# A change to a kernel

A Trainium2 kernel in Tile for eight cores. Each change is traced through the code before it is run; then its result is given, and at the end why.

## The inputs

From the reference program:

~~~python
kernel_name = 'mk_adaln_ffn_d1_seqx_r4_2280d0'
~~~

The reference program's inputs, by name, type and shape, before any split over the cores:

~~~text
x: bfloat16 [64, 64, 512]
cond_2048: bfloat16 [64, 512]
L0_cond_coupling: bfloat16 [512, 512]
L0_cond_bias: bfloat16 [512]
L0_ffn_gate_w: bfloat16 [8, 512]
L0_ffn_gate_bias: bfloat16 [8]
L0_ffn_shared_gw: bfloat16 [1408, 512]
L0_ffn_shared_dw: bfloat16 [512, 704]
L0_ffn_up_w: bfloat16 [8, 704, 512]
L0_ffn_down_w: bfloat16 [8, 512, 352]
~~~

## The kernel

This version passes the check below.

~~~python
import numpy as np
import concourse.bass as bass
from concourse import mybir
from concourse.masks import make_identity
F32 = mybir.dt.float32
BF = mybir.dt.bfloat16
U32 = mybir.dt.uint32
AF = mybir.ActivationFunctionType
OP = mybir.AluOpType
ET = mybir.EngineType
H, EPS, ALPHA, BETA, CL = 0.01, 0.08, 0.7, 0.8, 20.0
SHIFT = ALPHA / BETA
T = 64
GROUPS = [16, 16, 16, 12, 4]
ALL = [list(range(8))]
CS = [H / 2, H / 2, H, H / 6]
def linear_forms():
    e = np.eye(6)
    d, p, q, q2, q3, q4 = e
    a1, a2 = H / 2 * EPS, H * EPS
    p2 = p + a1 * (q - BETA * p)
    p3 = p + a1 * (q2 - BETA * p2)
    p4 = p + a2 * (q3 - BETA * p3)
    g1 = H / 2 * (d - p)
    d2 = q + H / 2 * (d - p2)
    d3 = q + H * (d - p3)
    en = (q2 + 2 * q3 - q) / 3 + H / 6 * (d - p4)
    pn = (p2 + 2 * p3 + p4 - p) / 3 + a2 / 6 * (q4 - BETA * p4)
    return np.stack([g1, d2, d3, en, pn])
LF = linear_forms()
U0 = LF[1, 1] / LF[1, 2]
UI = [U0, LF[0, 1], LF[1, 1], LF[2, 1]]
UO = UI[1:] + UI[:1]
KU = [-CS[s] / 3 * UI[s] ** 3 / UO[s] for s in range(4)]
KV = [k * UI[s] / UO[s] for s, k in enumerate([CS[0] + 1.0, CS[1], CS[2], CS[3] + 1.0 / 3])]
QCL = CL / abs(U0)
TB = [(0, 4), (4, 12), (12, 28), (28, 44), (44, 64)]
def input_shard_spec():
    c = ("core_a", "core_b", "hbm")
    return {"x": (c, None, None), "cond_2048": (c, None)}
class Tasks:
    def __init__(self):
        self.q = {"pe": [], "act": [], "dve": [], "pool": []}
        self.now = 0
    def add(self, eng, cost, fn, deps=(), after=()):
        t = {"cost": cost, "fn": fn, "deps": list(deps), "after": list(after), "at": None}
        self.q[eng].append(t)
        return t
    def ready(self, t):
        return all(d["at"] is not None and d["at"] < self.now for d in t["deps"]) and all(d["at"] is not None for d in t["after"])
    def run(self, eng, budget):
        Q = self.q[eng]
        i = 0
        while i < min(len(Q), 12):
            if Q[i]["cost"] <= budget and self.ready(Q[i]):
                t = Q.pop(i)
                t["fn"]()
                t["at"] = self.now
                budget -= t["cost"]
                i = 0
            else:
                i += 1
    def flush(self):
        while any(self.q.values()):
            self.now += 1
            for e in ("pe", "act", "dve", "pool"):
                self.run(e, 2000)
def kernel(tc, ins, outs):
    nc = tc.nc
    V, S, G, PE = nc.vector, nc.scalar, nc.gpsimd, nc.tensor
    x, cond, out = ins["x"], ins["cond_2048"], outs[0]
    with tc.sbuf_pool(name="const", bufs=1) as cp, tc.sbuf_pool(name="wk", bufs=3) as wk, \
         tc.sbuf_pool(name="fw", bufs=4) as fw, tc.sbuf_pool(name="grp", bufs=2) as gp, \
         tc.psum_pool(name="ps", bufs=1) as pp, tc.psum_pool(name="gu", bufs=3) as pgu, \
         tc.psum_pool(name="acc", bufs=1) as pacc, tc.psum_pool(name="misc", bufs=1) as pm:
        warm = cp.tile([128, 1], F32, name="warm")
        V.memset(warm[:], 0.0)
        S.activation(warm[:], warm[:], AF.Tanh)
        cb = cp.tile([8, 512], BF, name="cb")
        nc.gpsimd.dma_start(out=cb[:], in_=cond[:, :])
        bb = cp.tile([4, 128], BF, name="bb")
        nc.gpsimd.dma_start(out=bb[:], in_=ins["L0_cond_bias"].rearrange("(a b) -> a b", b=128))
        CT = cp.tile([128, 4, 512], BF, name="CT")
        nc.sync.dma_start_transpose(out=CT[:], in_=ins["L0_cond_coupling"][:, :])
        XT = cp.tile([128, 4, 512], BF, name="XT")
        nc.sync.dma_start_transpose(out=XT[:], in_=x[:, :, :].rearrange("b t n -> (b t) n"))
        gwb = cp.tile([8, 512], BF, name="gwb")
        nc.gpsimd.dma_start(out=gwb[:], in_=ins["L0_ffn_gate_w"][:, :])
        gbias = cp.tile([128, 8], BF, name="gbias")
        nc.gpsimd.dma_start(out=gbias[:], in_=ins["L0_ffn_gate_bias"].rearrange("(o e) -> o e", o=1).to_broadcast([128, 8]))
        SGT = cp.tile([128, 4, 1408], BF, name="SGT")
        nc.sync.dma_start_transpose(out=SGT[:], in_=ins["L0_ffn_shared_gw"][:, :])
        SDT = cp.tile([128, 6, 512], BF, name="SDT")
        for j in range(5):
            nc.sync.dma_start_transpose(out=SDT[:, j:j + 1, :], in_=ins["L0_ffn_shared_dw"][:, j * 128:j * 128 + 128])
        UPT = [cp.tile([128, 4, 704], BF, name=f"UPT{e}") for e in range(8)]
        DNT = [cp.tile([128, 3, 512], BF, name=f"DNT{e}") for e in range(8)]
        for e in range(8):
            nc.sync.dma_start_transpose(out=UPT[e][:], in_=ins["L0_ffn_up_w"][e, :, :])
            for j in range(2):
                nc.sync.dma_start_transpose(out=DNT[e][:, j:j + 1, :], in_=ins["L0_ffn_down_w"][e, :, j * 128:j * 128 + 128])
        identf = cp.tile([128, 128], F32, name="identf")
        make_identity(nc, identf[:])
        rag = cp.tile([128, 8, 4, 96], BF, name="rag")
        for e in range(8):
            nc.gpsimd.dma_start(out=rag[:, e, :, :], in_=ins["L0_ffn_down_w"][e, :, 256:352].rearrange("(a p) h -> p a h", p=128))
        rags = cp.tile([128, 4, 64], BF, name="rags")
        nc.gpsimd.dma_start(out=rags[:], in_=ins["L0_ffn_shared_dw"][:, 640:704].rearrange("(a p) h -> p a h", p=128))
        Q3 = [cp.tile([128, 4, 8, 4], F32, name=f"Q3_{i}") for i in range(6)]
        for t_ in Q3:
            V.memset(t_[:, :, :, 0], 0.0)
        DL = [cp.tile([128, 4, 32, 4], F32, name=f"DL{i}") for i in range(2)]
        for t_ in DL:
            for s in range(4):
                for c, v in enumerate((KU[s], 0.0, KV[s])):
                    V.memset(t_[:, s, :, c], float(v))
        cbf = cp.tile([8, 512], F32, name="cbf")
        V.tensor_copy(cbf[:], cb[:])
        bbf = cp.tile([4, 128], F32, name="bbf")
        V.tensor_copy(bbf[:], bb[:])
        mps = pm.tile([128, 512], F32, name="mps")
        for k in range(4):
            PE.transpose(mps[:, k * 8:k * 8 + 8], cbf[:, k * 128:(k + 1) * 128], identf[:8, :8])
        PE.transpose(mps[:, 32:36], bbf[:, :], identf[:4, :4])
        qraw0 = cp.tile([128, 4, 8], F32, name="qraw0")
        V.tensor_scalar(qraw0[:], mps[:, 0:32].rearrange("p (a b) -> p a b", a=4), float(1 / U0), 0.0, OP.mult, OP.add)
        for c in range(3):
            V.tensor_copy(Q3[0][:, :, :, c + 1], qraw0[:])
        p0 = cp.tile([128, 32], F32, name="p0")
        V.tensor_scalar(p0[:], mps[:, 0:32], -SHIFT, None, OP.add)
        RD = [float(LF[s, 0] / LF[s, 1]) for s in range(4)]
        bs = cp.tile([128, 4, 4], F32, name="bs")
        for s in range(4):
            V.tensor_scalar(bs[:, s, :], mps[:, 32:36], -SHIFT, RD[s], OP.add, OP.mult)
        DDt = [cp.tile([128, hi - lo, 4, 32], F32, name=f"DD{lo}") for lo, hi in TB]
        def dd_op(eng, blk, s, k):
            lo, hi = TB[blk]
            dst = DDt[blk][:, :, s, k * 8:k * 8 + 8].rearrange("p t b -> p b t")
            src = XT[:, k, :].rearrange("p (b t) -> p b t", t=T)[:, :, lo:hi]
            if eng is V:
                V.tensor_scalar(dst, src, RD[s], bs[:, s, k:k + 1], OP.mult, OP.add)
            else:
                S.activation(dst, src, AF.Identity, bias=bs[:, s, k:k + 1], scale=RD[s])
        for s in range(4):
            for k in range(4):
                dd_op(V, 0, s, k)
        identb = cp.tile([128, 128], BF, name="identb")
        V.tensor_copy(identb[:], identf[:])
        gwf = cp.tile([8, 512], F32, name="gwf")
        V.tensor_copy(gwf[:], gwb[:])
        gbf = cp.tile([128, 8], F32, name="gbf")
        V.tensor_copy(gbf[:], gbias[:])
        for k in range(4):
            PE.transpose(mps[:, 64 + k * 8:72 + k * 8], gwf[:, k * 128:(k + 1) * 128], identf[:8, :8])
        GWT = cp.tile([128, 4, 8], F32, name="GWT")
        V.tensor_copy(GWT[:], mps[:, 64:96].rearrange("p (a b) -> p a b", a=4))
        iota8i = cp.tile([128, 8], mybir.dt.int32, name="iota8i")
        G.iota(iota8i[:], pattern=[[1, 8]], base=0, channel_multiplier=0)
        iota8 = cp.tile([128, 8], F32, name="iota8")
        V.tensor_copy(iota8[:], iota8i[:])
        every_out = out[:, :, :].rearrange("(r b) t n -> t b r n", b=8)
        TK = Tasks()
        def weight_tasks():
            for e in range(9):
                psr = {}
                w = 96 if e < 8 else 64
                def tr(e=e, psr=psr, w=w):
                    psr["t"] = pm.tile([128, 512], BF, name="mps")
                    for a in range(4):
                        src = rag[:, e, a, :] if e < 8 else rags[:, a, :]
                        PE.transpose(psr["t"][:w, a * 128:(a + 1) * 128], src, identb[:])
                def ev(lo, e=e, psr=psr, w=w):
                    dst = DNT[e][:w, 2, lo:lo + 256] if e < 8 else SDT[:w, 5, lo:lo + 256]
                    S.activation(dst, psr["t"][:w, lo:lo + 256], AF.Copy)
                a_ = TK.add("pe", 250, tr, [prev_ev] if e else [])
                TK.add("act", 310, lambda f=ev: f(0), [a_])
                prev_ev = TK.add("act", 310, lambda f=ev: f(256), [a_])
            return prev_ev
        def ffn(t0, ts, QF):
            n = ts * 8
            L = {}
            xn = gp.tile([128, 512], BF, name="xn")
            for i in range(ts):
                nc.sync.dma_start(out=xn[i * 8:i * 8 + 8, :], in_=x[:, t0 + i, :])
            QB = gp.tile([128, 4, 128], BF, name="QB")
            for c in range(2):
                tqb = TK.add("act", 310, lambda c=c: S.activation(QB[:, 2 * c:2 * c + 2, :n], QF[:, 2 * c:2 * c + 2, :n], AF.Copy))
            def tl(nm, shape, dt=F32):
                L[nm] = gp.tile(shape, dt, name=nm)
                return L[nm]
            def gate():
                L["lg"] = pm.tile([128, 512], F32, name="mps")
                for k in range(4):
                    PE.matmul(L["lg"][:n, 0:8], QF[:, k, :n], GWT[:, k, :], start=(k == 0), stop=(k == 3))
            def gact():
                S.activation(tl("lt", [128, 8])[:n], L["lg"][:n, 0:8], AF.Tanh, scale=0.5)
                S.activation(tl("ls", [128, 8])[:n], L["lg"][:n, 0:8], AF.Silu)
                S.activation(tl("lg_", [128, 8])[:n], L["lg"][:n, 0:8], AF.Copy)
            steps = [
                ("pool", lambda: G.tensor_scalar(tl("lm", [128, 8])[:n], L["lg_"][:n], -1.0, 0.0, OP.min, OP.add)),
                ("pool", lambda: G.tensor_scalar(tl("mk", [128, 8])[:n], L["lg_"][:n], -1.0, 0.0, OP.is_lt, OP.add)),
                ("pool", lambda: G.tensor_scalar(tl("s1", [128, 8])[:n], L["lt"][:n], 0.5, 0.5, OP.mult, OP.add)),
                ("dve", lambda: V.reciprocal(tl("lr", [128, 8])[:n], L["lm"][:n])),
                ("pool", lambda: G.tensor_tensor(tl("s2", [128, 8])[:n], L["ls"][:n], L["lr"][:n], OP.mult)),
                ("pool", lambda: G.tensor_tensor(tl("s3", [128, 8])[:n], L["s2"][:n], L["s1"][:n], OP.subtract)),
                ("pool", lambda: G.tensor_tensor(tl("s4", [128, 8])[:n], L["s3"][:n], L["mk"][:n], OP.mult)),
                ("pool", lambda: G.tensor_tensor(tl("sc", [128, 8])[:n], L["s4"][:n], L["s1"][:n], OP.add)),
                ("pool", lambda: G.tensor_tensor(tl("sb", [128, 8])[:n], L["sc"][:n], gbf[:n], OP.add)),
                ("dve", lambda: V.max(tl("mx", [128, 8])[:n], L["sb"][:n])),
                ("dve", lambda: V.max_index(tl("mi", [128, 8], U32)[:n], L["mx"][:n], L["sb"][:n])),
                ("dve", lambda: V.tensor_copy(tl("mif", [128, 2])[:n], L["mi"][:n, 0:2])),
                ("dve", lambda: V.scalar_tensor_tensor(tl("o1", [128, 8])[:n], iota8[:n], L["mif"][:n, 0:1], L["sc"][:n], OP.is_equal, OP.mult)),
                ("dve", lambda: V.scalar_tensor_tensor(tl("o2", [128, 8])[:n], iota8[:n], L["mif"][:n, 1:2], L["sc"][:n], OP.is_equal, OP.mult)),
                ("pool", lambda: G.tensor_tensor(tl("ws", [128, 8])[:n], L["o1"][:n], L["o2"][:n], OP.add)),
                ("dve", lambda: V.reduce_sum(tl("wsum", [128, 1])[:n], L["ws"][:n], axis=mybir.AxisListType.X)),
                ("dve", lambda: V.reciprocal(tl("wr", [128, 1])[:n], L["wsum"][:n])),
                ("dve", lambda: V.tensor_scalar(tl("we", [128, 8], BF)[:n], L["ws"][:n], L["wr"][:n, 0:1], None, OP.mult)),
            ]
            tg0 = TK.add("pe", 400, gate, [tqb] + ([self_prev["misc"]] if self_prev["misc"] else []))
            tga = TK.add("act", 300, gact, [tg0])
            jobs = []
            for j in range(6):
                w = 128 if j < 5 else 64
                jobs.append((SGT, 704 + j * 128, j * 128, w, SDT[:w, j, :], None))
            for e in range(8):
                for j in range(3):
                    w = 128 if j < 2 else 96
                    jobs.append((UPT[e], j * 128, 352 + j * 128, w, DNT[e][:w, j, :], e))
            nj = len(jobs)
            st = [dict() for _ in jobs]
            dn_t = []
            def down_task(i, W, w, dn, e):
                def down():
                    if i == 0:
                        L["acc"] = pacc.tile([128, 512], F32, name="acc")
                    if i == 0:
                        PE.matmul(L["acc"][:n, :], identb[:n, :n], xn[:n, :], start=True, stop=False)
                    PE.matmul(L["acc"][:n, :], st[i]["h"][:w, :n], dn, start=False, stop=(i == nj - 1))
                deps = [st[i]["th"]]
                if i == 0 and self_prev["acc"]:
                    deps.append(self_prev["acc"])
                st[i]["td"] = TK.add("pe", 264, down, deps, [st[i - 1]["td"]] if i else [])
            rt = {}
            def routing():
                prev, peng = tga, "act"
                for eng, f in steps:
                    t_ = TK.add(eng, 75 if eng == "dve" else 150, f, [prev] if eng != peng else [], [prev] if eng == peng else [])
                    prev, peng = t_, eng
                tl("WE", [128, 8, 128], BF)
                tcp = prev
                for hf in range(2):
                    def wmm(hf=hf):
                        L["wps"] = pm.tile([128, 512], F32, name="mps")
                        for e in range(4):
                            ee = hf * 4 + e
                            PE.matmul(L["wps"][:, e * 128:e * 128 + n], L["we"][:n, ee:ee + 1].to_broadcast([n, 128]), identb[:n, :n], start=True, stop=True)
                    tm_ = TK.add("pe", 220, wmm, [tcp])
                    for e2 in range(2):
                        def wcp(hf=hf, e2=e2):
                            S.activation(L["WE"][:, hf * 4 + e2 * 2:hf * 4 + e2 * 2 + 2, :n],
                                         L["wps"][:].rearrange("p (a b) -> p a b", a=4)[:, e2 * 2:e2 * 2 + 2, :n], AF.Copy)
                        tcp = TK.add("act", 310, wcp, [tm_])
                self_prev["misc"] = tcp
                rt["tWE"] = tcp
            LAG = 3
            for i, (W, go, uo, w, dn, e) in enumerate(jobs):
                if i == 2:
                    routing()
                d0 = [tqb]
                hist = self_prev["h"]
                if len(hist) >= 3:
                    d0.append(hist[-3])
                def mmp(hf, k0, i=i, W=W, os=(go, uo), w=w):
                    if hf == 0 and k0 == 0:
                        st[i]["gu"] = pgu.tile([128, 2, 128], F32, name="gu")
                    o = os[hf]
                    for k in range(k0, k0 + 2):
                        PE.matmul(st[i]["gu"][:w, hf, :n], W[:, k, o:o + w], QB[:, k, :n], start=(k == 0), stop=(k == 3))
                t2 = None
                for hf in range(2):
                    for k0 in (0, 2):
                        t2 = TK.add("pe", 132, lambda hf=hf, k0=k0, f=mmp: f(hf, k0), d0, [t2] if t2 else ([self_prev["gu"]] if self_prev["gu"] else []))
                self_prev["gu"] = t2
                def act(i=i, w=w):
                    st[i]["sg"] = fw.tile([128, 128], BF, name="sg")
                    S.activation(st[i]["sg"][:w, :n], st[i]["gu"][:w, 0, :n], AF.Silu)
                t3 = TK.add("act", 160, act, [t2])
                def hmul(lo, hi, i=i, w=w):
                    if lo == 0:
                        st[i]["h"] = fw.tile([128, 128], BF, name="h")
                    V.tensor_tensor(st[i]["h"][:w, lo:hi], st[i]["sg"][:w, lo:hi], st[i]["gu"][:w, 1, lo:hi], OP.mult)
                hs, h2s = self_prev["hc"], self_prev["h2c"]
                t4 = TK.add("dve", 200, lambda f=hmul: f(0, n), [t3], [hs[-4]()] if len(hs) >= 4 else [])
                self_prev["h"].append(t4)
                st[i]["th"] = t4
                if e is not None:
                    def wmul(i=i, w=w, e=e):
                        h2 = fw.tile([128, 128], BF, name="h2")
                        G.tensor_tensor(h2[:w, :n], st[i]["h"][:w, :n], L["WE"][:w, e, :n], OP.mult)
                        st[i]["h"] = h2
                    st[i]["th"] = tw = TK.add("pool", 383, wmul, [t4, rt["tWE"]], [h2s[-4]()] if len(h2s) >= 4 else [])
                    h2s.append(lambda i=i: st[i]["td"])
                    hs.append(lambda tw=tw: tw)
                else:
                    hs.append(lambda i=i: st[i]["td"])
                if i >= LAG:
                    down_task(i - LAG, *[jobs[i - LAG][a] for a in (0, 3, 4, 5)])
            for i in range(nj - LAG, nj):
                down_task(i, *[jobs[i][a] for a in (0, 3, 4, 5)])
            last = st[nj - 1]["td"]
            res = tl("res", [128, 512], BF)
            for c in range(2):
                lastd = TK.add("act", 270, lambda c=c: S.activation(res[:n, c * 256:(c + 1) * 256], L["acc"][:n, c * 256:(c + 1) * 256], AF.Copy), [last])
            self_prev["acc"] = lastd
            def send():
                every = gp.tile([128, 8, 512], BF, name="every")
                with tc.collective(replica_groups=ALL, shared_outs=[every[:n]], sems=1) as cc:
                    (recv,) = cc.sems
                    inc = cc.remote_dma_broadcast_einops(every[:n], res[:n], remote_sem=recv, repeat="R p f -> S p R f")
                    cc.wait_inc(recv, inc, acquire=[every[:n]])
                for i in range(ts):
                    nc.sync.dma_start(out=every_out[t0 + i], in_=every[i * 8:i * 8 + 8, :, :])
            TK.add("pool", 300, send, [lastd])
        self_prev = {"misc": None, "acc": None, "h": [], "gu": None, "hc": [], "h2c": []}
        CH = [(0, 1), (1, 2), (2, 4)]
        with tc.manual_schedule(engines={ET.PE, ET.Activation, ET.DVE, ET.Pool}):
            ddt = {b_: [TK.add("act", 300 if b_ > 1 else 250, lambda b_=b_, s=s, k=k: dd_op(S, b_, s, k)) for s in range(4) for k in range(4)] for b_ in (1, 2)}
            self_prev["misc"] = weight_tasks()
            ddt.update({b_: [TK.add("act", 310, lambda b_=b_, s=s, k=k: dd_op(S, b_, s, k)) for s in range(4) for k in range(4)] for b_ in (3, 4)})
            def sc(nm, src, c):
                t_ = wk.tile([128, 32], F32, name=nm)
                S.activation(t_[:], src, AF.Copy, scale=float(c))
                return t_
            def add(nm, a, b):
                t_ = wk.tile([128, 32], F32, name=nm)
                G.tensor_tensor(t_[:], a, b, OP.add)
                return t_
            def vec(q3_):
                return q3_[:, :, :, 1].rearrange("p a b -> p (a b)")
            def drive(t):
                b_ = [i for i, (lo, hi) in enumerate(TB) if lo <= t < hi][0]
                return DDt[b_][:, t - TB[b_][0], :, :]
            def first_d(t, p):
                if t < T:
                    for b_, lst in ddt.items():
                        if TB[b_][0] == t:
                            for k_ in lst:
                                if k_["at"] is None:
                                    TK.q["act"].remove(k_)
                                    k_["fn"]()
                                    k_["at"] = TK.now
                    G.tensor_tensor(DL[t % 2][:, 0, :, 3], p[:], drive(t)[:, 0, :], OP.add)
            q3 = Q3[0]
            qi = 1
            p = p0
            thsrc = qraw0
            t0 = 0
            first_d(0, p0)
            for ts in GROUPS:
                QF = gp.tile([128, 4, 128], F32, name="QF", bufs=3)
                for t in range(t0, t0 + ts):
                    D = DL[t % 2]
                    for s in range(4):
                        TK.now += 1
                        th = []
                        for lo, hi in CH:
                            th_ = wk.tile([128, hi - lo, 8], BF, name=f"th{lo}")
                            src = thsrc[:, lo:hi, :] if s == 0 else q3[:, lo:hi, :, 1]
                            S.activation(th_[:], src, AF.Tanh, scale=float(UI[s]))
                            th += [th_[:, i, :] for i in range(hi - lo)]
                        qv = vec(q3)
                        if s == 0:
                            qbase = q3
                            pD = wk.tile([128, 3, 32], F32, name="pD")
                            G.tensor_tensor(pD[:], p[:].unsqueeze(1).to_broadcast([128, 3, 32]), drive(t)[:, 1:4, :], OP.add)
                            G.tensor_tensor(D[:, 1, :, 3], pD[:, 0, :], qv, OP.add)
                            pc = sc("pc", p[:], LF[4, 1])
                            aq3 = sc("aq3", qv, LF[2, 2] * U0 / UI[3])
                            cq = sc("cq", qv, LF[4, 2] * U0)
                            g4 = sc("g4", pD[:, 2, :], LF[3, 1] / U0)
                            aq4 = sc("aq4", qv, LF[3, 2])
                        elif s == 1:
                            x1 = sc("x1", qv, LF[2, 3] * UI[1] / UI[3])
                            x2 = sc("x2", qv, LF[3, 3] * UI[1] / U0)
                            x3 = sc("x3", qv, LF[4, 3] * UI[1])
                            if t > 0:
                                S.activation(QFp[:, :, qcol:qcol + 8], qbase[:, :, :, 1], AF.Copy, scale=float(U0))
                        elif s == 2:
                            y1 = sc("y1", qv, LF[3, 4] * UI[2] / U0)
                            y2 = sc("y2", qv, LF[4, 4] * UI[2])
                        TK.run("act", (0, 170, 400, 630)[s])
                        As = wk.tile([128, 4, 8, 4], F32, name="As")
                        Af, qf = (a.rearrange("p a b c -> p (a b c)") for a in (As[:], q3[:]))
                        dfl = D[:, s, :, :].rearrange("p a b -> p (a b)")
                        for lo in (0, 64):
                            V.tensor_tensor_scan(Af[:, lo:lo + 64], qf[:, lo:lo + 64], dfl[:, lo:lo + 64], 0.0, OP.mult, OP.add)
                            if s == 3 and lo == 0:
                                pa = wk.tile([128, 32], F32, name="pa")
                                V.scalar_tensor_tensor(pa[:], qv, float(LF[4, 5] * UI[3]), P2[:], OP.mult, OP.add)
                        if s == 3:
                            p = wk.tile([128, 32], F32, name="pn")
                            V.tensor_scalar(p[:], pa[:], CL - SHIFT, -CL - SHIFT, OP.min, OP.max)
                        TK.run("dve", (0, 205, 205, 0)[s])
                        if s == 1:
                            t3 = add("t3", pD[:, 1, :], aq3[:])
                            e0 = add("e0", g4[:], aq4[:])
                            P0 = add("P0", pc[:], cq[:])
                            G.tensor_tensor(D[:, 2, :, 3], t3[:], x1[:], OP.add)
                            e1 = add("e1", e0[:], x2[:])
                            P1 = add("P1", P0[:], x3[:])
                        elif s == 2:
                            G.tensor_tensor(D[:, 3, :, 3], e1[:], y1[:], OP.add)
                            P2 = add("P2", P1[:], y2[:])
                            TK.run("pool", 410)
                        elif s == 3:
                            TK.run("pool", 500)
                            first_d(t + 1, p)
                        icw = [pp.tile([128, 4, hi - lo, 8], F32, name=f"ic{lo}") for lo, hi in CH]
                        ic = [a[:, 0, :, :] for a in icw]
                        def dst(m):
                            return icw[m][:, :, 0, :] if m < 2 else icw[2][:, :, m - 2, :]
                        def mm(m, k):
                            PE.matmul(dst(m), CT[:, k, m * 128:(m + 1) * 128], th[k].unsqueeze(1).to_broadcast([128, 4, 8]), start=(k == 0 and m != 3), stop=(k == 3), skip_group_check=True)
                        for k in range(2):
                            for m in range(4):
                                mm(m, k)
                        for m in range(4):
                            for k in (2, 3):
                                mm(m, k)
                        TK.run("pe", 490)
                        if s < 3:
                            qn = Q3[qi % 6]
                            qi += 1
                            for i, (lo, hi) in enumerate(CH):
                                w = (hi - lo) * 8
                                icf = ic[i].rearrange("p a b -> p (a b)")
                                V.scalar_tensor_tensor(qn[:, lo:hi, :, 1:4].rearrange("p a b c -> p (a b) c"),
                                                       icf.unsqueeze(2).to_broadcast([128, w, 3]), float(CS[s] / UO[s]),
                                                       As[:, lo:hi, :, 3].rearrange("p a b -> p (a b)").unsqueeze(2).to_broadcast([128, w, 3]), OP.mult, OP.add)
                            q3 = qn
                        else:
                            qraw = wk.tile([128, 4, 8], F32, name="qraw")
                            for i, (lo, hi) in enumerate(CH):
                                V.scalar_tensor_tensor(qraw[:, lo:hi, :], ic[i], float(CS[s] / UO[s]), As[:, lo:hi, :, 3], OP.mult, OP.add)
                            qn = Q3[qi % 6]
                            qi += 1
                            for lo, hi in ((0, 2), (2, 4)):
                                V.tensor_scalar(qn[:, lo:hi, :, 1:4].rearrange("p a b c -> p (a b) c"),
                                                qraw[:, lo:hi, :].rearrange("p a b -> p (a b)").unsqueeze(2).to_broadcast([128, 16, 3]), float(QCL), -float(QCL), OP.min, OP.max)
                            q3 = qn
                            thsrc = qraw
                            QFp, qcol = QF, (t - t0) * 8
                if t == T - 1:
                    S.activation(QFp[:, :, qcol:qcol + 8], q3[:, :, :, 1], AF.Copy, scale=float(U0))
                TK.now += 1
                print("TASKS", t0, {k: (len(v), sum(a["cost"] for a in v)) for k, v in TK.q.items()}, flush=True)
                pend = (t0, ts, QF)
                t0 += ts
                if t == T - 1:
                    ffn(*pend)
                else:
                    ffn(*pend)
            TK.flush()
~~~

## The check

Each version is built for the chip and then run in the instruction-level simulator with its race detector on. The run must end, and the outputs must be finite and agree with the reference within bounds. A version can fail by a data race, a semaphore race, a deadlock, NaN or inf, wrong values, a read of memory that it has not written, or a refusal by the build. The simulator fills memory that was never written with NaN and refuses most reads of bytes that still belong to an earlier tile. Tile gives a tile its slot at its first write; tiles of one tag take their slots in the order in which the code first writes them, while other ready work may be reordered; a deadlock over slots is found when the kernel is built. The race detector takes semaphore waits and drains, with what follows from them, as order. Queue order serves between TensorE's matmuls and transposes, except in the row-tile case below; on another engine it does not order a compute instruction's write after an earlier compute instruction's read, whatever the distance. It also counts as data races, when nothing orders them, two engines on one PSUM bank and 32-partition quadrant, reads included; two matmuls from different row tiles of one tiling mode into one bank and quadrant; and two Pool instructions in which different Q7 cores both read or both write the same 16 partitions, the cores being counted from each operand's start partition. A wait on an engine's compute instruction covers its earlier compute instructions. Most reads of SBUF or PSUM bytes last written under another tensor's name are refused, padding included.

## Change 1, to the kernel above

~~~diff
--- before.py
+++ after.py
@@ -11,7 +11,7 @@
 H, EPS, ALPHA, BETA, CL = 0.01, 0.08, 0.7, 0.8, 20.0
 SHIFT = ALPHA / BETA
 T = 64
-GROUPS = [16, 16, 16, 12, 4]
+GROUPS = [16, 15, 14, 11, 8]
 ALL = [list(range(8))]
 CS = [H / 2, H / 2, H, H / 6]
 def linear_forms():
@@ -64,7 +64,7 @@
         while any(self.q.values()):
             self.now += 1
             for e in ("pe", "act", "dve", "pool"):
-                self.run(e, 2000)
+                self.run(e, 700)
 def kernel(tc, ins, outs):
     nc = tc.nc
     V, S, G, PE = nc.vector, nc.scalar, nc.gpsimd, nc.tensor
@@ -91,21 +91,18 @@
         SGT = cp.tile([128, 4, 1408], BF, name="SGT")
         nc.sync.dma_start_transpose(out=SGT[:], in_=ins["L0_ffn_shared_gw"][:, :])
         SDT = cp.tile([128, 6, 512], BF, name="SDT")
-        for j in range(5):
-            nc.sync.dma_start_transpose(out=SDT[:, j:j + 1, :], in_=ins["L0_ffn_shared_dw"][:, j * 128:j * 128 + 128])
+        for j in range(6):
+            c0 = min(j * 128, 576)
+            nc.sync.dma_start_transpose(out=SDT[:, j:j + 1, :], in_=ins["L0_ffn_shared_dw"][:, c0:c0 + 128])
         UPT = [cp.tile([128, 4, 704], BF, name=f"UPT{e}") for e in range(8)]
         DNT = [cp.tile([128, 3, 512], BF, name=f"DNT{e}") for e in range(8)]
         for e in range(8):
             nc.sync.dma_start_transpose(out=UPT[e][:], in_=ins["L0_ffn_up_w"][e, :, :])
-            for j in range(2):
-                nc.sync.dma_start_transpose(out=DNT[e][:, j:j + 1, :], in_=ins["L0_ffn_down_w"][e, :, j * 128:j * 128 + 128])
+            for j in range(3):
+                c0 = min(j * 128, 224)
+                nc.sync.dma_start_transpose(out=DNT[e][:, j:j + 1, :], in_=ins["L0_ffn_down_w"][e, :, c0:c0 + 128])
         identf = cp.tile([128, 128], F32, name="identf")
         make_identity(nc, identf[:])
-        rag = cp.tile([128, 8, 4, 96], BF, name="rag")
-        for e in range(8):
-            nc.gpsimd.dma_start(out=rag[:, e, :, :], in_=ins["L0_ffn_down_w"][e, :, 256:352].rearrange("(a p) h -> p a h", p=128))
-        rags = cp.tile([128, 4, 64], BF, name="rags")
-        nc.gpsimd.dma_start(out=rags[:], in_=ins["L0_ffn_shared_dw"][:, 640:704].rearrange("(a p) h -> p a h", p=128))
         Q3 = [cp.tile([128, 4, 8, 4], F32, name=f"Q3_{i}") for i in range(6)]
         for t_ in Q3:
             V.memset(t_[:, :, :, 0], 0.0)
@@ -158,24 +155,11 @@
         G.iota(iota8i[:], pattern=[[1, 8]], base=0, channel_multiplier=0)
         iota8 = cp.tile([128, 8], F32, name="iota8")
         V.tensor_copy(iota8[:], iota8i[:])
+        G.memset(SDT[0:64, 5, :], 0.0)
+        for e in range(8):
+            G.memset(DNT[e][0:32, 2, :], 0.0)
         every_out = out[:, :, :].rearrange("(r b) t n -> t b r n", b=8)
         TK = Tasks()
-        def weight_tasks():
-            for e in range(9):
-                psr = {}
-                w = 96 if e < 8 else 64
-                def tr(e=e, psr=psr, w=w):
-                    psr["t"] = pm.tile([128, 512], BF, name="mps")
-                    for a in range(4):
-                        src = rag[:, e, a, :] if e < 8 else rags[:, a, :]
-                        PE.transpose(psr["t"][:w, a * 128:(a + 1) * 128], src, identb[:])
-                def ev(lo, e=e, psr=psr, w=w):
-                    dst = DNT[e][:w, 2, lo:lo + 256] if e < 8 else SDT[:w, 5, lo:lo + 256]
-                    S.activation(dst, psr["t"][:w, lo:lo + 256], AF.Copy)
-                a_ = TK.add("pe", 250, tr, [prev_ev] if e else [])
-                TK.add("act", 310, lambda f=ev: f(0), [a_])
-                prev_ev = TK.add("act", 310, lambda f=ev: f(256), [a_])
-            return prev_ev
         def ffn(t0, ts, QF):
             n = ts * 8
             L = {}
@@ -220,22 +204,21 @@
             tga = TK.add("act", 300, gact, [tg0])
             jobs = []
             for j in range(6):
-                w = 128 if j < 5 else 64
-                jobs.append((SGT, 704 + j * 128, j * 128, w, SDT[:w, j, :], None))
+                o = min(j * 128, 576)
+                jobs.append((SGT, 704 + o, o, SDT[:, j, :], None))
             for e in range(8):
                 for j in range(3):
-                    w = 128 if j < 2 else 96
-                    jobs.append((UPT[e], j * 128, 352 + j * 128, w, DNT[e][:w, j, :], e))
+                    o = min(j * 128, 224)
+                    jobs.append((UPT[e], o, 352 + o, DNT[e][:, j, :], e))
             nj = len(jobs)
             st = [dict() for _ in jobs]
-            dn_t = []
-            def down_task(i, W, w, dn, e):
+            def down_task(i):
+                dn = jobs[i][3]
                 def down():
                     if i == 0:
                         L["acc"] = pacc.tile([128, 512], F32, name="acc")
-                    if i == 0:
                         PE.matmul(L["acc"][:n, :], identb[:n, :n], xn[:n, :], start=True, stop=False)
-                    PE.matmul(L["acc"][:n, :], st[i]["h"][:w, :n], dn, start=False, stop=(i == nj - 1))
+                    PE.matmul(L["acc"][:n, :], st[i]["h"], dn, start=False, stop=(i == nj - 1))
                 deps = [st[i]["th"]]
                 if i == 0 and self_prev["acc"]:
                     deps.append(self_prev["acc"])
@@ -262,51 +245,75 @@
                         tcp = TK.add("act", 310, wcp, [tm_])
                 self_prev["misc"] = tcp
                 rt["tWE"] = tcp
-            LAG = 3
-            for i, (W, go, uo, w, dn, e) in enumerate(jobs):
-                if i == 2:
+            last_group = t0 + ts == T
+            hist, hfree, h2free = self_prev["h"], self_prev["hc"], self_prev["h2c"]
+            def after(lst, k):
+                return [f() for f in lst[-k]] if len(lst) >= k else []
+            for pr in range(nj // 2):
+                i0 = 2 * pr
+                if pr == 1:
                     routing()
-                d0 = [tqb]
-                hist = self_prev["h"]
-                if len(hist) >= 3:
-                    d0.append(hist[-3])
-                def mmp(hf, k0, i=i, W=W, os=(go, uo), w=w):
-                    if hf == 0 and k0 == 0:
-                        st[i]["gu"] = pgu.tile([128, 2, 128], F32, name="gu")
-                    o = os[hf]
+                P = {}
+                def mmp(it, hf, k0, i0=i0, P=P):
+                    if (it, hf, k0) == (0, 0, 0):
+                        P["gu"] = pgu.tile([128, 2, 2, 128], F32, name="gu")
+                    W, o = jobs[i0 + it][0], jobs[i0 + it][1 + hf]
                     for k in range(k0, k0 + 2):
-                        PE.matmul(st[i]["gu"][:w, hf, :n], W[:, k, o:o + w], QB[:, k, :n], start=(k == 0), stop=(k == 3))
-                t2 = None
-                for hf in range(2):
-                    for k0 in (0, 2):
-                        t2 = TK.add("pe", 132, lambda hf=hf, k0=k0, f=mmp: f(hf, k0), d0, [t2] if t2 else ([self_prev["gu"]] if self_prev["gu"] else []))
+                        PE.matmul(P["gu"][:, hf, it, :n], W[:, k, o:o + 128], QB[:, k, :n], start=(k == 0), stop=(k == 3))
+                d0 = [tqb] + hist[-3:-2]
+                t2 = self_prev["gu"]
+                for it in range(2):
+                    for hf in range(2):
+                        for k0 in (0, 2):
+                            t2 = TK.add("pe", 132, lambda a=(it, hf, k0), f=mmp: f(*a), d0, [t2] if t2 else [])
                 self_prev["gu"] = t2
-                def act(i=i, w=w):
-                    st[i]["sg"] = fw.tile([128, 128], BF, name="sg")
-                    S.activation(st[i]["sg"][:w, :n], st[i]["gu"][:w, 0, :n], AF.Silu)
-                t3 = TK.add("act", 160, act, [t2])
-                def hmul(lo, hi, i=i, w=w):
-                    if lo == 0:
-                        st[i]["h"] = fw.tile([128, 128], BF, name="h")
-                    V.tensor_tensor(st[i]["h"][:w, lo:hi], st[i]["sg"][:w, lo:hi], st[i]["gu"][:w, 1, lo:hi], OP.mult)
-                hs, h2s = self_prev["hc"], self_prev["h2c"]
-                t4 = TK.add("dve", 200, lambda f=hmul: f(0, n), [t3], [hs[-4]()] if len(hs) >= 4 else [])
-                self_prev["h"].append(t4)
-                st[i]["th"] = t4
-                if e is not None:
-                    def wmul(i=i, w=w, e=e):
-                        h2 = fw.tile([128, 128], BF, name="h2")
-                        G.tensor_tensor(h2[:w, :n], st[i]["h"][:w, :n], L["WE"][:w, e, :n], OP.mult)
-                        st[i]["h"] = h2
-                    st[i]["th"] = tw = TK.add("pool", 383, wmul, [t4, rt["tWE"]], [h2s[-4]()] if len(h2s) >= 4 else [])
-                    h2s.append(lambda i=i: st[i]["td"])
-                    hs.append(lambda tw=tw: tw)
+                def silu(P=P):
+                    P["sg"] = fw.tile([128, 2, 128], BF, name="sg")
+                    S.activation(P["sg"][:, :, :n], P["gu"][:, 0, :, :n], AF.Silu)
+                def ucopy(P=P):
+                    P["ub"] = fw.tile([128, 2, 128], BF, name="ub")
+                    S.activation(P["ub"][:, :, :n], P["gu"][:, 1, :, :n], AF.Copy)
+                ta = TK.add("act", 270, silu, [t2], hist[-4:-3])
+                tb = TK.add("act", 270, ucopy, [t2], hist[-4:-3])
+                def hmul(P=P, i0=i0):
+                    P["h"] = fw.tile([128, 2, 128], BF, name="h")
+                    V.tensor_tensor(P["h"][:, :, :n], P["sg"][:, :, :n], P["ub"][:, :, :n], OP.mult)
+                    for it in range(2):
+                        st[i0 + it]["h"] = P["h"][:, it, :n]
+                t4 = TK.add("dve", 200, hmul, [ta, tb], after(hfree, 4))
+                hist.append(t4)
+                e0, e1 = jobs[i0][4], jobs[i0 + 1][4]
+                if e0 is None:
+                    st[i0]["th"] = st[i0 + 1]["th"] = t4
+                    hfree.append([lambda it=it: st[it]["td"] for it in (i0, i0 + 1)])
                 else:
-                    hs.append(lambda i=i: st[i]["td"])
-                if i >= LAG:
-                    down_task(i - LAG, *[jobs[i - LAG][a] for a in (0, 3, 4, 5)])
-            for i in range(nj - LAG, nj):
-                down_task(i, *[jobs[i][a] for a in (0, 3, 4, 5)])
+                    def wmul(eng, lo, hi, P=P, i0=i0, es=(e0, e1)):
+                        if lo == 0:
+                            P["h2"] = fw.tile([128, 2, 128], BF, name="h2")
+                        if hi - lo == 1:
+                            we = L["WE"][:, es[lo]:es[lo] + 1, :n]
+                        elif es[0] == es[1]:
+                            we = L["WE"][:, es[0]:es[0] + 1, :n].to_broadcast([128, 2, n])
+                        else:
+                            we = L["WE"][:, es[0]:es[0] + 2, :n]
+                        eng.tensor_tensor(P["h2"][:, lo:hi, :n], P["h"][:, lo:hi, :n], we, OP.mult)
+                        for it in range(lo, hi):
+                            st[i0 + it]["h"] = P["h2"][:, it, :n]
+                    if last_group:
+                        tw = TK.add("dve", 200, lambda f=wmul: f(V, 0, 2), [rt["tWE"]], after(h2free, 4) + [t4])
+                        st[i0]["th"] = st[i0 + 1]["th"] = tw
+                        hfree.append([lambda tw=tw: tw])
+                    else:
+                        tw = TK.add("pool", 400, lambda f=wmul: f(G, 0, 1), [t4, rt["tWE"]], after(h2free, 4))
+                        tw2 = TK.add("pool", 400, lambda f=wmul: f(G, 1, 2), [t4, rt["tWE"]], [tw])
+                        st[i0]["th"], st[i0 + 1]["th"] = tw, tw2
+                        hfree.append([lambda tw=tw2: tw])
+                    h2free.append([lambda it=it: st[it]["td"] for it in (i0, i0 + 1)])
+                if pr >= 1:
+                    down_task(i0 - 2)
+                    down_task(i0 - 1)
+            down_task(nj - 2)
+            down_task(nj - 1)
             last = st[nj - 1]["td"]
             res = tl("res", [128, 512], BF)
             for c in range(2):
@@ -324,9 +331,10 @@
         self_prev = {"misc": None, "acc": None, "h": [], "gu": None, "hc": [], "h2c": []}
         CH = [(0, 1), (1, 2), (2, 4)]
         with tc.manual_schedule(engines={ET.PE, ET.Activation, ET.DVE, ET.Pool}):
-            ddt = {b_: [TK.add("act", 300 if b_ > 1 else 250, lambda b_=b_, s=s, k=k: dd_op(S, b_, s, k)) for s in range(4) for k in range(4)] for b_ in (1, 2)}
-            self_prev["misc"] = weight_tasks()
-            ddt.update({b_: [TK.add("act", 310, lambda b_=b_, s=s, k=k: dd_op(S, b_, s, k)) for s in range(4) for k in range(4)] for b_ in (3, 4)})
+            ddt = {}
+            for b_ in range(1, 5):
+                ddt[b_] = [TK.add(("act", "dve")[k % 2], (310, 200)[k % 2], lambda b_=b_, s=s, k=k: dd_op((S, V)[k % 2], b_, s, k))
+                           for s in range(4) for k in range(4)]
             def sc(nm, src, c):
                 t_ = wk.tile([128, 32], F32, name=nm)
                 S.activation(t_[:], src, AF.Copy, scale=float(c))
@@ -346,7 +354,7 @@
                         if TB[b_][0] == t:
                             for k_ in lst:
                                 if k_["at"] is None:
-                                    TK.q["act"].remove(k_)
+                                    [q_.remove(k_) for q_ in TK.q.values() if k_ in q_]
                                     k_["fn"]()
                                     k_["at"] = TK.now
                     G.tensor_tensor(DL[t % 2][:, 0, :, 3], p[:], drive(t)[:, 0, :], OP.add)
@@ -383,12 +391,12 @@
                             x1 = sc("x1", qv, LF[2, 3] * UI[1] / UI[3])
                             x2 = sc("x2", qv, LF[3, 3] * UI[1] / U0)
                             x3 = sc("x3", qv, LF[4, 3] * UI[1])
-                            if t > 0:
-                                S.activation(QFp[:, :, qcol:qcol + 8], qbase[:, :, :, 1], AF.Copy, scale=float(U0))
                         elif s == 2:
                             y1 = sc("y1", qv, LF[3, 4] * UI[2] / U0)
                             y2 = sc("y2", qv, LF[4, 4] * UI[2])
-                        TK.run("act", (0, 170, 400, 630)[s])
+                        elif t > 0:
+                            S.activation(QFp[:, :, qcol:qcol + 8], qbase[:, :, :, 1], AF.Copy, scale=float(U0))
+                        TK.run("act", (0, 280, 400, 545)[s])
                         As = wk.tile([128, 4, 8, 4], F32, name="As")
                         Af, qf = (a.rearrange("p a b c -> p (a b c)") for a in (As[:], q3[:]))
                         dfl = D[:, s, :, :].rearrange("p a b -> p (a b)")
~~~

### Trace

1. The diff in order. GROUPS becomes 16, 15, 14, 11, 8. `flush` runs with budget 700. SDT and DNT get one more transposing DMA each, at clamped columns 576 and 224. `rag`, `rags` and `weight_tasks` go, and two sets of Pool memsets come. Jobs all have width 128, with `o` clamped. `down_task` takes only `i`. Jobs run in pairs: `gu` [128,2,2,128] F32 in PSUM, and `sg`, `ub`, `h`, `h2` [128,2,128] in `fw`. The last group multiplies by WE on VectorE. The `dd_op` tasks are split over the act and dve queues. `first_d` removes a task from any queue. The QF copy moves from `s == 1` to `s == 3`, and the act budgets go from (0,170,400,630) to (0,280,400,545).

2. Groups: 16+15+14+11+8 = 64 = T, so n is 128, 120, 112, 88, 64. All fit 128 columns, and `last_group` is true only for t0 = 56. In `flush`, the dearest task costs 400, below 700, so no task is unaffordable there.

3. Clamped weights. For j = 5, SDT row r holds column 576+r; rows 0..63 repeat columns 576..639 of j = 4, and `G.memset(SDT[0:64, 5, :], 0.0)` zeroes them. For j = 2, DNT row r holds column 224+r; rows 0..31 repeat 224..255 and are zeroed. The job offsets match: gate 224 and up 352+224 = 576, ending at 704; the shared gate is 704+576 = 1280, ending at 1408. The duplicated hidden units meet zero rows, so each unit counts once. The memsets follow the DMAs on the same tile names, whose writes Tile orders. The DMAs are still issued from sync, one stream, and the destinations are SBUF bf16.

4. PSUM. One `gu` tile is 2·2·128·4 = 2048 bytes, exactly one bank; three of them, plus three `ic`, one `acc` and one `mps`, make 8. Does a `start` damage a neighbour in the bank? The chain runs (it,hf) = (0,0),(0,1),(1,0),(1,1), each group finishing k = 3 before the next starts. The Trainium skill's PSUM page says that `first_mm` clears bits and not data, so completed quarters keep their sums. This closes.

5. Rotation. Pair 3 takes `hist[-3:-2]`, the `hmul` of pair 0, after both ScalarE readers of that `gu`; with two entries the slice is empty. `sg` and `ub` of pair 4 come after `hmul` of pair 0. `h` of pair 4 comes after the consumers of pair 0, from `hfree`; those `td` entries exist, since downs lag by one pair. `h2` looks back four expert pairs in the same way. In the non-last groups `tw2` follows `tw`, so `P["h2"]` exists before its second half is written. No slot cycle appears.

6. Task windows. The PE queue after `tg0` is eight tasks of pair 0, then two `wmm`, eight tasks of pair 1, and down 0 and 1. With the two `wmm` waiting at the head, the other ten fill the window of 12 and can proceed, so no stall is visible.

7. SBUF space falls: `rag` 6144 and `rags` 512 bytes leave, while `fw` grows from 3·4·256 = 3072 to 4·4·512 = 8192 bytes, a growth of 5120. Operands: the new VectorE and Pool products read SBUF only, and PSUM is read by ScalarE.

8. `first_d`: `k_ in q_` compares dictionaries, and distinct tasks differ in `fn`, so only the intended one goes.

9. Now the moved QF copy: `elif t > 0: S.activation(QFp[:, :, qcol:qcol + 8], qbase[:, :, :, 1], ...)` runs at s = 3 of step t and stores the column block of step t-1. For group 0, `ffn(0, 16, QF)` is called after t = 15. At that point blocks up to t = 14 are stored, columns 0..119. Columns 120..127 are stored only at s = 3 of t = 16.

10. Question: can `tqb` be emitted before that? Its add is `TK.add("act", 310, lambda c=c: S.activation(QB[..., :n], QF[:, 2 * c:2 * c + 2, :n], AF.Copy))`, with no deps and no after. `ready` is therefore true at once, and only budget and queue position hold it back.

11. Queue position. The act queue begins with 4 blocks × 4 s × 2 even k = 32 tasks of cost 310, all without deps. Per step: s = 0 gives 0; s = 1 gives 280, none; s = 2 gives 400, one task with 90 left; s = 3 gives 545, one task with 235 left. That is two per step. Through t = 0..15 exactly 32 tasks are emitted. `first_d(4)`, called in step 3 after that stage's act run, finds the 8 act tasks of block 1 already done, and block 2's are done after step 7, so nothing changes the count. After t = 15 the act queue is empty.

12. Step t = 16. Both `tqb` tasks now stand at the head. s = 0: budget 0. s = 1: 280 < 310, and `gact` is not ready. s = 2: `y1` and `y2` are issued, then `TK.run("act", 400)` pops `tqb` c = 0 at cost 310. It reads `QF[:, 0:2, :128]`. The store into columns 120..127 comes one stage later. Under `manual_schedule` with Activation listed, this code order is the order of the engine, and Tile can only derive dependencies on writes already traced; there is none for these bytes.

13. What is in those bytes? Group 0's QF is the first tile of its tag, with bufs=3, so its slot has no earlier QF in it. Only columns 0..119 were written, 8 at a time. Columns 120..127 of k = 0 and 1 were never written, and the simulator has filled such memory with NaN. `tqb` c = 1 runs at s = 3 after the store and is sound.

14. In the code before the change the store stood at s = 1, ahead of that stage's run with budget 170, so s = 2 was the first stage able to afford 310 and the store preceded it. The move removes that order.

15. Forecast. The weights, banks, rotations and space hold. The read at t = 16, s = 2 of unwritten QF columns is fixed by the build-time task order and does not depend on the schedule of the chip. The first symptom is expected as a read of never-written memory.

Verdict before the run: it reads memory that it has not written, or goes out of bounds (chance of passing: 4 in 100).

### Result

The version read memory that it had not written, or went out of bounds.

~~~text
concourse.bass_interp.WorkerFailure: Worker process crashed during simulation: 1 (exit code 1), 2 (exit code 1), 3 (exit code 1), 4 (exit code 1), 5 (exit code 1), 6 (exit code 1), 7 (exit code 1), 8 (exit code 1)
Worker 1 raised RuntimeError: Attempt to read data for sbuf tensor QF_304 (id: 56) accessed memory that's partially uninitialized
(The other workers' errors are in this exception's `raised`, and on stderr.)
~~~

## Trying a fix

Steps 9 to 13 found this fault. The message names `QF_304`, partially uninitialized, on worker 1: at t = 16, s = 2, `tqb` c = 0 reads `QF[:, 0:2, :128]`, while columns 120..127 are stored at s = 3. The store must precede s = 2's act run.

~~~diff
--- before.py
+++ after.py
@@ -395,6 +395,6 @@
                             y1 = sc("y1", qv, LF[3, 4] * UI[2] / U0)
                             y2 = sc("y2", qv, LF[4, 4] * UI[2])
-                        elif t > 0:
-                            S.activation(QFp[:, :, qcol:qcol + 8], qbase[:, :, :, 1], AF.Copy, scale=float(U0))
+                            if t > 0:
+                                S.activation(QFp[:, :, qcol:qcol + 8], qbase[:, :, :, 1], AF.Copy, scale=float(U0))
                         TK.run("act", (0, 280, 400, 545)[s])
                         As = wk.tile([128, 4, 8, 4], F32, name="As")
~~~

The store now stands under `s == 2`, before `TK.run("act", 400)`. Stages 0 and 1 have budgets 0 and 280, below the 310 of `tqb`, so every group's copies follow its last column block; the gate depends on `tqb`. `qbase` is still intact in its rotation of six, and no tile is added. The remaining risk is a later fault that the early stop hid, in the paired jobs or the broadcasts of 120 and 88 rows; the deps checked show none. Chance of passing: 86 in 100.

The patched version passed the check.

The pass shows that a store ahead of the stage-2 run is enough. It does not test the store's position apart from the stage budgets, and the patched version was not run on a chip. The patch cures the fault: the copies now read stored columns. It gives up the store's place at `s == 3`. It rests on 280 < 310, not on a dep; a dep of `tqb` on the store, or the old place at `s == 1`, would also serve.

## Why change 1 failed

The deciding rule comes from the code and the message: with no deps on `tqb`, only position and budget can put a store before it. Before the change the store stood at s = 1, ahead of every stage that could afford the copy.

A chip would be harmed. The Trainium skill's PSUM page calls ScalarE's queue strict FIFO, so the read precedes the store and 8 token columns of two of QB's four chunks hold stale bytes (not run).

The trace in hindsight. The forecast before the first run was right. Steps 9 to 13 decided it, and recounted they hold, as do the eight PSUM banks, the 2048-byte `gu` tile and the 5120-byte growth of `fw`. The failing run got past the build, so no deadlock over slots was found in it; it says nothing of the values from the clamped weights. Those lines stand unchanged in the patched version, which passed. The message does not print the group, so group 0 rests on the count of the act queue.

To carry over. When a store is moved to a later stage of a hand-built schedule, check every task that reads its bytes: none may be emitted before the store. Its deps, direct or through another task, its place in the queue, the stage budgets or its being added only after the store must hold it back until then.
